# A change to a kernel

A Trainium2 kernel in raw Bass. Each change is traced through the code before it is run; then its result is given, and at the end why.

## The inputs

From the reference program:

~~~python
kernel_name = 'mk_xattn_ffn_d2_seqx_r4_46dfd6'
~~~

The reference program's inputs, by name, type and shape:

~~~text
x: float32 [2, 1024, 256]
ctx_768: float32 [2, 77, 192]
L0_xattn_Wq: float32 [256, 1024]
L0_xattn_Wk: float32 [192, 1024]
L0_xattn_Wv: float32 [192, 1024]
L0_xattn_Wo: float32 [1024, 256]
L0_xattn_bo: float32 [256]
L0_xattn_q_down: float32 [256, 32]
L0_xattn_q_up: float32 [32, 1024]
L0_xattn_q_alpha: float32 [1]
L0_xattn_k_down: float32 [192, 32]
L0_xattn_k_up: float32 [32, 1024]
L0_xattn_k_alpha: float32 [1]
L0_xattn_v_down: float32 [192, 32]
L0_xattn_v_up: float32 [32, 1024]
L0_xattn_v_alpha: float32 [1]
L0_xattn_o_down: float32 [1024, 32]
L0_xattn_o_up: float32 [32, 256]
L0_xattn_o_alpha: float32 [1]
L0_xattn_Wk_ipa: float32 [192, 1024]
L0_xattn_Wv_ipa: float32 [192, 1024]
L0_ffn_Wr1: float32 [256, 64]
L0_ffn_br1: float32 [64]
L0_ffn_Wr2: float32 [64, 8]
L0_ffn_br2: float32 [8]
L0_ffn_Ws1: float32 [256, 1024]
L0_ffn_bs1: float32 [1024]
L0_ffn_Ws2: float32 [1024, 256]
L0_ffn_bs2: float32 [256]
L0_ffn_We1: float32 [8, 256, 1024]
L0_ffn_be1: float32 [8, 1024]
L0_ffn_We2: float32 [8, 1024, 256]
L0_ffn_be2: float32 [8, 256]
L1_xattn_Wq: float32 [256, 256]
L1_xattn_bq: float32 [256]
L1_xattn_Wk: float32 [256, 192]
L1_xattn_bk: float32 [256]
L1_xattn_Wv: float32 [256, 192]
L1_xattn_bv: float32 [256]
L1_xattn_Wo: float32 [256, 256]
L1_xattn_bo: float32 [256]
L1_ffn_router_w: float32 [256, 8]
L1_ffn_w_in: float32 [8, 256, 256]
L1_ffn_b_in: float32 [8, 256]
L1_ffn_w_out: float32 [8, 256, 256]
L1_ffn_b_out: float32 [8, 256]
~~~

## The kernel

This version passes the check below. Parts that the changes do not touch are left out, as marked.

~~~python
import math
from contextlib import ExitStack
import concourse.bass as bass
from concourse import mybir
FP = mybir.dt.float32
FR = mybir.dt.float32r
I32 = mybir.dt.int32
ALU = mybir.AluOpType
ACT = mybir.ActivationFunctionType
AX = mybir.AxisListType
P = 128
NB, SEQ, D = 2, 1024, 256
TOK = NB * SEQ
NT = TOK // P
DK = D // P
KEYS, IPA, DC = 77, 4, 192
CP, CK = 96, 2
RANK = 32
E, TOPK = 8, 2
TOKEN, GATE, ROW = D, D + 1, D + 2
ST = 256
UNITS = (TOK * TOPK + E * (P - 1)) // P
SINGLES = E - 1
PAIRS = (UNITS - SINGLES) // 2
ROUTED = PAIRS + SINGLES
SLOTS = PAIRS * ST + (SINGLES + 1) * P
EPS = 1e-5
LOW = 32
SPLIT = LOW + 1
# ... lines 30 to 48 left out
LAYERS = [
# ... lines 50 to 55 left out
    def __init__(self, sync, tensor, gpsimd, vector, scalar, evacuated):
        self.sync, self.tensor, self.gpsimd, self.vector, self.scalar = sync, tensor, gpsimd, vector, scalar
        self.evacuated = evacuated
def run(nc, *stages):
    with nc.Block() as block:
        @block.sync
        def _(sp):
            for s in stages:
                s.sync(sp)
        @block.tensor
        def _(pe):
            for s in stages:
                s.tensor(pe)
        @block.gpsimd
        def _(pool):
            for s in stages:
                s.gpsimd(pool)
        @block.vector
        def _(dve):
            for s in stages:
                s.vector(dve)
        @block.scalar
        def _(act):
            for s in stages:
                s.scalar(act)
def stage_over(eng, before):
    if before:
        done, n = before.evacuated
        eng.wait_ge(done, n)
def wait(eng, sem, value):
    if not isinstance(value, int) or value > 0:
        eng.wait_ge(sem, value)
def one(ap, i):
    return ap[:, i:i + 1] if isinstance(i, int) else ap[:, bass.ds(i, 1)]
def product(nc, out, lhs, rhs, start, stop):
    (lh, ll), (rh, rl) = lhs, rhs
    nc.tensor.matmul(out, lh, rh, start=start, stop=False)
    nc.tensor.matmul(out, lh, rl, start=False, stop=False)
    return nc.tensor.matmul(out, ll, rh, start=False, stop=stop)
class Prepare:
    def __init__(self, nc, g, x, sem):
        self.nc, self.g, self.x = nc, g, x
        self.s_x, self.s_c, self.s_st = sem("prep_x_loaded"), sem("prep_const"), sem("prep_stats")
        self.s_zf = sem("prep_zero_tile")
    def load(self, sp):
        sp.dma_start(self.g.X[:], self.x.rearrange("(t p) d -> p t d", p=P)).then_inc(self.s_x, 16)
    def zero_slots(self, sp):
        rows = self.g.xs.rearrange("(a p) d -> p a d", p=P)
        sp.wait_ge(self.s_zf, 3)
        for a in range(0, rows.shape[1], 2):
            sp.dma_start(rows[:, a:a + 2, :], self.g.zero[:]).then_inc(self.g.s_zeroed, 16)
        for acc in self.g.acc[1:]:
            rows = acc[0:TOK].rearrange("(a p) d -> p a d", p=P)
            for a in range(0, NT, 2):
                sp.dma_start(rows[:, a:a + 2, :], self.g.zero[:, :, 0:D]).then_inc(self.g.s_zeroed, 16)
    def constants(self, pool):
        g, gp = self.g, self.nc.gpsimd
        gp.memset(g.ident[:], 0.0).then_inc(self.s_c, 1)
        gp.memset(g.before[:], 1.0).then_inc(self.s_c, 1)
        gp.memset(g.ones[:], 1.0).then_inc(self.s_c, 1)
        pool.wait_ge(self.s_c, 3)
        gp.affine_select(out=g.ident[:], in_=g.ident[:], compare_op=ALU.not_equal, fill=1.0,
                         base=0, pattern=[[-1, P]], channel_multiplier=1).then_inc(self.s_c, 1)
# ... lines 119 to 130 left out
    def ones(self, dve):
        dve.wait_ge(self.s_c, 8)
        self.nc.vector.tensor_copy(self.g.ones_r[:], self.g.ones[:]).then_inc(self.s_st, 1)
    def tile_statistics(self, dve, t):
        if t == 0:
            dve.wait_ge(self.s_x, 16)
        self.nc.vector.bn_stats(self.g.stats[:, t, :], self.g.X[:, t, :]).then_inc(self.s_st, 1)
    def statistics(self, dve):
        g, v = self.g, self.nc.vector
        dve.wait_ge(self.s_st, 1 + NT)
        for t in range(NT):
            last = v.bn_aggr(g.mv[:, t, :], g.stats[:, t, :])
        last.then_inc(self.s_st, 1)
        dve.wait_ge(self.s_st, 2 + NT)
class InverseDeviation:
    def __init__(self, nc, g, sem, tag):
        self.nc, self.g = nc, g
        self.s_v, self.s_q, self.s_r = sem(tag + "_var_eps"), sem(tag + "_sqrt"), sem(tag + "_chain")
    def act(self, act):
        act.wait_ge(self.s_v, 1)
        self.nc.scalar.activation(self.g.sq[:], self.g.ve[:], ACT.Sqrt).then_inc(self.s_q, 1)
    def dve(self, dve):
        g, v, s_r = self.g, self.nc.vector, self.s_r
        v.tensor_scalar(g.ve[:], g.mv[:, :, 1], EPS, None, ALU.add).then_inc(self.s_v, 1)
        dve.wait_ge(self.s_q, 1)
        v.reciprocal(g.rstd[:], g.sq[:]).then_inc(s_r, 1)
# ... lines 157 to 165 left out
def first_setup(nc, ctx, own, g, L, w, sem, prepare):
    T = f"as{L.n}_"
# ... lines 168 to 179 left out
    HD = L.heads * dh
    NC = 2 * CK
    JB = NB * KEYS
    org = KEYS - IPA
    with ExitStack() as staged:
        raw = [staged.enter_context(nc.sbuf_tensor(T + name, [P, NC, HD], FP)) for name in ("wk", "wv")]
        rh, rl = (staged.enter_context(nc.sbuf_tensor(T + name, [P, 1, 2, NC, P], FR)) for name in ("wh0", "wl0"))
    g.Bh[L.n], g.Bl[L.n] = (own.enter_context(nc.sbuf_tensor(f"{name}{L.n}", [P, NB, L.chunks, D], FR)) for name in ("B_high", "B_low"))
    sb = lambda name, shape, dt=FP: ctx.enter_context(nc.sbuf_tensor(T + name, shape, dt))
    pb = lambda name, shape: ctx.enter_context(nc.psum_tensor(T + name, shape, FP))
# ... lines 190 to 214 left out
    def diagonal(gi, ks, vs):
        for hh in range(hp):
            rows, at = slice(dh * hh, dh * (hh + 1)), hh * KEYS
            for i, dst in enumerate((ks[rows, gi % 2, :, at:at + KEYS], vs[rows, :, at + off[gi]:at + off[gi] + KEYS])):
                yield dst, ps_kv[rows, gi % 2, i, 0:JB].rearrange("p (b j) -> p b j", b=NB)
    def sync(sp):
        for dst, src in small:
            sp.dma_start(dst[:], src).then_inc(s_c, 16)
        for i, s in enumerate(s_w):
            half = slice(i * HD // 2, (i + 1) * HD // 2)
            for dst, src in zip(raw, (w["wk"], w["wv"])):
                sp.dma_start(dst[:, :, half], src[:, :, half]).then_inc(s, 16)
            if i == 0:
                for dst, src in ranks:
# ... lines 229 to 233 left out
    def tensor(pe):
        def keys_values(gi):
            pe.wait_ge(s_wl, 2 * (gi + 1))
            wait(pe, s_bl, gi - 1)
            for i in range(2):
                for k in range(NC):
                    j = k + 1 if k else i
                    last = product(nc, ps_kv[:, gi % 2, i, 0:JB], (wh[gi % 2][:, 0, i, k, :], wl[gi % 2][:, 0, i, k, :]),
                                   (ch[:, j, :], cl[:, j, :]), k == 0, k == NC - 1)
            last.then_inc(s_kv, 1)
# ... lines 244 to 268 left out
        for i, (b, c0, nch) in enumerate(b_items):
# ... lines 270 to 279 left out
            last.then_inc(s_b, 1)
    def gpsimd(pool):
        gp = nc.gpsimd
        for zeros in (kh, kl, vh, vl):
# ... lines 284 to 288 left out
        for gi in range(G):
            for i in range(2):
                pool.wait_ge(s_wh, 2 * gi + i + 1)
                wait(pool, s_kv, gi - 1)
                gp.tensor_tensor(wl[gi % 2][:, 0, i], raw[i][:, :, cols(gi)], wh[gi % 2][:, 0, i], ALU.subtract).then_inc(s_wl, 1)
    def vector(dve):
# ... lines 295 to 299 left out
        v.memset(ci[:, :, :, 0:org], 0.0).then_inc(s_mask, 1)
        v.tensor_scalar(al[:], al[:], 1.0 / RANK, None, ALU.mult).then_inc(s_al, 1)
        def low_diagonal(gi):
            dve.wait_ge(s_bh, gi + 1)
            if gi == 0:
                dve.wait_ge(s_zero, 6)
            for (dst, src), (high, _) in zip(diagonal(gi, kl, vl), diagonal(gi, kh, vh)):
                last = v.tensor_tensor(dst, src, high, ALU.subtract)
            last.then_inc(s_bl, 1)
# ... lines 309 to 317 left out
        v.tensor_scalar(qd[:], qd[:], al[:, 0:1], None, ALU.mult)
        v.tensor_scalar(ou[:], ou[:], al[:, 3:4], None, ALU.mult).then_inc(s_al, 1)
        low_diagonal(0)
        prepare.ones(dve)
# ... lines 322 to 348 left out
        def high_w(gi):
            if gi % (G // 2) == 0:
                act.wait_ge(s_w[gi // (G // 2)], 32)
            wait(act, s_kv, gi - 1)
            for i in range(2):
                a.copy(wh[gi % 2][:, 0, i], raw[i][:, :, cols(gi)]).then_inc(s_wh, 1)
        def high_diagonal(gi):
            act.wait_ge(s_kv, gi + 1)
            wait(act, s_a, DK * (gi - 1))
            if gi == 0:
                act.wait_ge(s_zero, 6)
            for dst, src in diagonal(gi, kh, vh):
                last = a.copy(dst, src)
            last.then_inc(s_bh, 1)
# ... lines 363 to 393 left out
def attention_setup(nc, ctx, g, L, w, sem, prepare, before, early, after):
    T = f"as{L.n}_"
# ... lines 396 to 406 left out
    HD = L.heads * dh
    org = KEYS - IPA
    KA = min(DK, 512 // n)
    sb = lambda name, shape, dt=FP: ctx.enter_context(nc.sbuf_tensor(T + name, shape, dt))
    pb = lambda name, shape: ctx.enter_context(nc.psum_tensor(T + name, shape, FP))
# ... lines 412 to 447 left out
    def first_head(eng):
        keys = L.segments[0][1]
        eng.memset(head0[:, 0:keys], 1.0).then_inc(s_zero, 1)
        eng.memset(head0[:, keys:], 0.0).then_inc(s_zero, 1)
    def sync(sp):
        groups = () if early else ((loads, s_w), (loads_k, s_wk), (loads_v, s_wv), (loads_lq, s_lq), (loads_q, s_wq))
        for group, loaded in groups:
            for dst, src in group:
                sp.dma_start(dst[:], src).then_inc(loaded, 16)
        if prepare:
            prepare.load(sp)
        if prepare:
            prepare.zero_slots(sp)
        if before:
            before.sync(sp)
    n_u = 2
    def tensor(pe):
# ... lines 465 to 517 left out
        for i, (b, ch0, nch) in enumerate(b_items):
# ... lines 519 to 527 left out
            last.then_inc(s_b, 1)
    def gpsimd(pool):
        stage_over(pool, after)
        if prepare:
            prepare.constants(pool)
        if L.lora:
            nc.gpsimd.memset(kbd[:], 0.0).then_inc(s_zero, 1)
            first_head(nc.gpsimd)
        if early:
            nc.gpsimd.memset(g.row[:].bitcast(FP), 0.0).then_inc(s_row, 1)
    def vector(dve):
# ... lines 539 to 543 left out
        if L.lora:
            dve.wait_ge(s_w, 16 * n_w)
            nc.vector.memset(c[:, :, :, org:], 0.0).then_inc(s_mask, 1)
            nc.vector.memset(ci[:, :, :, 0:org], 0.0).then_inc(s_mask, 1)
            nc.vector.tensor_scalar(al[:], al[:], 1.0 / RANK, None, ALU.mult).then_inc(s_al, 1)
            nc.vector.memset(vbd[:], 0.0).then_inc(s_zero, 1)
            prepare.ones(dve)
            dve.wait_ge(s_al, 1)
            dve.wait_ge(s_lq, 16 * len(loads_lq))
            nc.vector.tensor_scalar(qd[:], qd[:], al[:, 0:1], None, ALU.mult)
            nc.vector.tensor_scalar(ou[:], ou[:], al[:, 3:4], None, ALU.mult).then_inc(s_al, 1)
        dve.wait_ge(s_zero, 4)
        def block_diagonal(gi):
# ... lines 557 to 569 left out
        def add_tile():
            if added[0] < NT:
                if before:
                    before.add(dve, added[0])
                else:
                    prepare.tile_statistics(dve, added[0])
                added[0] += 1
# ... lines 577 to 642 left out
def attention(nc, ctx, g, L, sem, after):
    T = f"at{L.n}_"
    s_xn, s_xt, s_xhi, s_xlo = sem(T + "xn"), sem(T + "x_transposed"), sem(T + "x_high"), sem(T + "x_low")
# ... lines 646 to 649 left out
    H, NS, CH = L.heads, len(L.segments), L.chunks
    sb = lambda name, shape, dt=FP: ctx.enter_context(nc.sbuf_tensor(T + name, shape, dt))
    pb = lambda name, shape: ctx.enter_context(nc.psum_tensor(T + name, shape, FP))
    xn = sb("xn", [P, 2, D])
# ... lines 654 to 663 left out
    NK, HB = L.banks, H // L.banks
# ... lines 665 to 671 left out
    def steps(eng, body, cuts):
        for lo, hi in cuts:
            if hi - lo < 4:
                for t in range(lo, hi):
                    body(t, t % 2)
            else:
                with eng.Fori(lo, hi - 1, 2) as i:
                    body(i, lo % 2)
                    body(i + 1, (lo + 1) % 2)
    def tensor(pe):
        stage_over(pe, after)
        def transpose_x(t, q):
            wait(pe, s_xn, t + 1)
            wait(pe, s_xlo, t)
            for k in range(DK):
                last = nc.tensor.transpose(ps_x[:, k * P:(k + 1) * P], xn[:, q, k * P:(k + 1) * P], g.ident[:])
            last.then_inc(s_xt, 1)
# ... lines 689 to 730 left out
    def vector(dve):
        stage_over(dve, after)
        def normalise(t, q):
            if isinstance(t, int) and t < 2:
                pass
            else:
                wait(dve, s_xt, t - 1)
            nc.vector.tensor_scalar(xn[:, q:q + 1, :], one(g.X, t), one(g.mv[:, :, 0], t), one(g.rstd, t),
                                    ALU.subtract, ALU.mult).then_inc(s_xn, 1)
        def low_x(t, q):
            wait(dve, s_xhi, t + 1)
            nc.vector.tensor_tensor(xl[:, q], ps_x[:, 0:D].rearrange("p (k t) -> p k t", k=DK), xh[:, q],
                                    ALU.subtract).then_inc(s_xlo, 1)
        def step(t, q):
# ... lines 745 to 748 left out
            if L.by_head and (not static or t + 1 < NT):
                wait(dve, s_exp, t + 1)
                nc.vector.tensor_reduce(maxima[:, :, :, 0:1], scores, AX.X, ALU.max).then_inc(s_mx, 1)
                wait(dve, s_mx, t + 2)
                nc.vector.tensor_scalar(mx[:], mx[:], -L.scale, None, ALU.mult).then_inc(s_sub, 1)
            elif not static or t + 1 < NT:
                for i, (j0, j1) in enumerate(L.segments):
# ... lines 756 to 788 left out
        def aggregate(t0):
            for t in range(t0, t0 + 4):
                nc.vector.bn_aggr(g.mv[:, t, :], g.stats[:, t, :]).then_inc(s_aggr, 1)
# ... lines 792 to 799 left out
    def scalar(act):
        stage_over(act, after)
        def high_x(t, q):
            wait(act, s_xt, t + 1)
            wait(act, s_s, t - 1)
            nc.scalar.copy(xh[:, q], ps_x[:, 0:D].rearrange("p (k t) -> p k t", k=DK)).then_inc(s_xhi, 1)
# ... lines 806 to 827 left out
        nc.scalar.preload_act_table(ACT.Sqrt)
    def gpsimd(pool):
        stage_over(pool, after)
        def step(t, q):
            wait(pool, s_inv, t + 1)
            e = pr[:, q, 0:L.cols].rearrange("p (h j) -> p h j", h=H)
            for i, (j0, j1) in enumerate(L.segments):
                last = nc.gpsimd.tensor_tensor(e[:, :, j0:j1], e[:, :, j0:j1],
                                               inv[:, :, i:i + 1].to_broadcast([P, H, j1 - j0]), ALU.mult)
            last.then_inc(s_pn, 1)
        with pool.Fori(0, NT - 1, 2) as i:
            step(i, 0)
            step(i + 1, 1)
    return Stage(lambda sp: None, tensor, gpsimd, vector, scalar, (s_res, NT))
def allocate(nc, ctx, sem):
    sb = lambda name, shape, dt=FP: ctx.enter_context(nc.sbuf_tensor(name, shape, dt))
# ... lines 844 to 847 left out
    g.ident, g.before, g.ones = sb("ident", [P, P]), sb("before", [P, P]), sb("ones", [P, P])
# ... lines 849 to 853 left out
    g.xs = nc.dram_tensor("slots_in", [SLOTS, ROW], FP, kind="Internal").ap()
    g.acc = [nc.dram_tensor(f"accumulated{a}", [TOK + P, D], FP, kind="Internal").ap() for a in range(ST // P)]
    g.Ah, g.Al, g.Bh, g.Bl = {}, {}, {}, {}
    return g
def attention_operands(nc, ctx, g, L):
    sb = lambda name, shape: ctx.enter_context(nc.sbuf_tensor(f"{name}{L.n}", shape, FR))
    g.Ah[L.n], g.Al[L.n] = sb("A_high", [P, NB, DK, L.cols]), sb("A_low", [P, NB, DK, L.cols])
    if not L.lora:
        g.Bh[L.n], g.Bl[L.n] = sb("B_high", [P, NB, L.chunks, D]), sb("B_low", [P, NB, L.chunks, D])
        g.row = sb("row", [P, NB, L.cols])
class Chain:
    def __init__(self, nc, sem, T):
        self.nc, self.sem, self.done = nc, sem(T + "chain"), 0
    def link(self, dve, ins):
        self.done += 1
        ins.then_inc(self.sem, 1)
        dve.wait_ge(self.sem, self.done)
    def prefix(self, dve, bufs, n):
        v, src, to, d = self.nc.vector, bufs[0], 1, 1
        while d < n:
            dst = bufs[to]
            self.link(dve, v.tensor_copy(dst[:, 0:d, :], src[:, 0:d, :]))
            self.link(dve, v.tensor_tensor(dst[:, d:n, :], src[:, d:n, :], src[:, 0:n - d, :], ALU.add))
            src, to, d = dst, 3 - to, 2 * d
        return src
# ... lines 879 to 887 left out
    def choose(p, best, idx, is_it):
        link(v.tensor_reduce(best[:], p[:], AX.X, ALU.max))
        link(v.tensor_tensor(b.eq[:], p[:], e8(best), ALU.is_equal))
        link(v.scalar_tensor_tensor(out=b.tmp[:], in0=b.eq[:], scalar=-float(E), in1=b.far[:], op0=ALU.mult, op1=ALU.add))
        link(v.tensor_reduce(idx[:], b.tmp[:], AX.X, ALU.min))
        link(v.tensor_tensor(is_it[:], g.iota_e[:], e8(idx), ALU.is_equal))
# ... lines 894 to 896 left out
class Dense:
    CT = 4
    def __init__(self, nc, ctx, g, L, w, sem):
        self.nc, self.g, self.L, self.w, self.sem = nc, g, L, w, sem
        T = self.T = "d_"
        sb = lambda name, shape, dt=FP: ctx.enter_context(nc.sbuf_tensor(T + name, shape, dt))
        self.NC, self.NE, self.W = NT // self.CT, E, DK * L.hid
        C = self.CT * P
# ... lines 905 to 914 left out
    def load(self, sp, e):
        q = e % 2
        wait(sp, self.s_w1l, e - 1)
        sp.dma_start(self.w1s[:, q, :], self.w["w1"][e]).then_inc(self.s_w1d[q], 16)
        wait(sp, self.s_w2l, e - 1)
        sp.dma_start(self.w2s[:, q, :], self.w["w2"][e]).then_inc(self.s_w2d[q], 16)
        wait(sp, self.s_h, self.L.m1 * self.NC * (e - 1))
        sp.dma_start(self.b1s[:, q, :], self.w["b1"][e]).then_inc(self.s_b1d[q], 16)
    def high_w1(self, act, e, q):
        act.wait_ge(self.s_w1d[q], 8 * e + (8 if q else 16))
        self.nc.scalar.copy(self.w1h[:, q, :], self.w1s[:, q, :]).then_inc(self.s_w1h, 1)
    def high_w2(self, act, e, q):
        act.wait_ge(self.s_w2d[q], 8 * e + (8 if q else 16))
        self.nc.scalar.copy(self.w2h[:, q, :], self.w2s[:, q, :]).then_inc(self.s_w2h, 1)
    def low_w1(self, dve, e, q):
        dve.wait_ge(self.s_w1h, e + 1)
        self.nc.vector.tensor_tensor(self.w1l[:, q, :], self.w1s[:, q, :], self.w1h[:, q, :],
                                     ALU.subtract).then_inc(self.s_w1l, 1)
    def low_w2(self, dve, e, q):
        dve.wait_ge(self.s_w2h, e + 1)
        self.nc.vector.tensor_tensor(self.w2l[:, q, :], self.w2s[:, q, :], self.w2h[:, q, :],
                                     ALU.subtract).then_inc(self.s_w2l, 1)
    def prepare(self):
        nc, g, sem, T, CT, NC = self.nc, self.g, self.sem, self.T, self.CT, self.NC
        C = CT * P
        xh, xl, ex = self.xh, self.xl, self.ex
        deviation = InverseDeviation(nc, g, sem, T + "ln")
        s_w, s_rh, s_rl = sem(T + "router_loaded"), sem(T + "router_high"), sem(T + "router_low")
        s_xn, s_t = sem(T + "xn"), sem(T + "transposed")
        s_xh, s_xl = sem(T + "x_high"), sem(T + "x_low")
        s_r, s_rc, s_lg, s_mx, s_sh = (sem(T + n) for n in ("logits_t", "logits_t_copied", "logits", "max", "shifted"))
        with ExitStack() as ctx:
            sb = lambda name, shape, dt=FP: ctx.enter_context(nc.sbuf_tensor(T + name, shape, dt))
            pb = lambda name, shape: ctx.enter_context(nc.psum_tensor(T + name, shape, FP))
            xn = sb("xn", [P, NT, D])
            rt, rh, rl = sb("router", [P, DK, E]), sb("router_h", [P, DK, E], FR), sb("router_l", [P, DK, E], FR)
            lt, mx, sh = sb("logits_t", [E, 2, C]), sb("mx", [P, NT, 1]), sb("sh", [P, NT, E])
            ps_x = pb("ps_x", [P, 2, DK, C])
            ps_r, ps_l = pb("ps_r", [E, 2, C]), pb("ps_l", [P, NT, E])
            with nc.Block() as block:
                @block.sync
                def _(sp):
                    sp.dma_start(rt[:], self.w["r"]).then_inc(s_w, 16)
                    for e in range(2):
                        self.load(sp, e)
                    sp.dma_start(self.b2d[:], self.w["b2d"]).then_inc(self.s_b, 16)
                @block.tensor
                def _(pe):
                    def transpose(c):
                        pe.wait_ge(s_xn, CT * (c + 1))
                        wait(pe, s_xl, c - 1)
                        for k in range(DK):
                            for a in range(CT):
                                last = nc.tensor.transpose(ps_x[:, c % 2, k, a * P:(a + 1) * P],
                                                           xn[:, c * CT + a, k * P:(k + 1) * P], g.ident[:])
                        last.then_inc(s_t, 1)
                    def tokens_first(c):
                        pe.wait_ge(s_rc, c + 1)
                        for a in range(CT):
                            last = nc.tensor.transpose(ps_l[:, c * CT + a, :], lt[:, c % 2, a * P:(a + 1) * P], g.ident[0:E, 0:E])
                        last.then_inc(s_lg, 1)
# ... lines 976 to 1009 left out
                def _(dve):
                    v = nc.vector
                    deviation.dve(dve)
                    def normalise(c):
                        for t in range(c * CT, (c + 1) * CT):
                            v.tensor_scalar(xn[:, t, :], g.X[:, t, :], g.mv[:, t, 0:1], g.rstd[:, t:t + 1],
                                            ALU.subtract, ALU.mult).then_inc(s_xn, 1)
                    normalise(0)
# ... lines 1018 to 1033 left out
    def run(self, out):
        nc, g, L, sem, T, CT, NC = self.nc, self.g, self.L, self.sem, self.T, self.CT, self.NC
        C, M1 = CT * P, L.m1
        PAIR = 2 * NC
# ... lines 1038 to 1044 left out
        with ExitStack() as ctx:
            sb = lambda name, shape, dt=FP: ctx.enter_context(nc.sbuf_tensor(T + name, shape, dt))
            pb = lambda name, shape: ctx.enter_context(nc.psum_tensor(T + name, shape, FP))
# ... lines 1048 to 1054 left out
            def steps(eng, body):
                for r in range(PAIR):
                    body(0, r)
                with eng.Fori(1, E // 2 - 1) as i:
                    for r in range(PAIR):
                        body(i, r)
                for r in range(PAIR + 1):
                    body(E // 2 - 1, r)
            with nc.Block() as block:
                @block.sync
                def _(sp):
                    for e in range(2, E):
                        self.load(sp, e)
                    for t in range(NT):
                        sp.wait_ge(s_x, (E - 1) * NT + t + 1)
                        sp.dma_start(out[t * P:(t + 1) * P, :], g.X[:, t, :]).then_inc(s_out, 16)
                    sp.wait_ge(s_out, 16 * NT)
                @block.tensor
                def _(pe):
                    def bias(c, o):
                        if c == 0:
                            pe.wait_ge(self.s_b, 16)
                            pe.wait_ge(s_wtt_sb, 1)
                        pe.wait_ge(s_x, CT * (c + 1))
                        rows = slice(CT * E * c, CT * E * (c + 1))
                        for a in range(0, CT, 2):
                            last = nc.tensor.matmul(ps_o[:, o, a:a + 2, :], wtt[rows, :], b2d[rows, a:a + 2, :], start=True, stop=True)
                        last.then_inc(s_bias, 1)
                    def body(i, r):
                        q, half = r % 2, r // NC % 2
                        first_pair = isinstance(i, int) and i == 0
                        if first_pair and r == 2:
# ... lines 1087 to 1090 left out
                        if r < PAIR:
                            if r % NC == 0:
                                pe.wait_ge(self.s_w1l, 2 * i + half + 1)
                            cs = slice(r % NC * C, (r % NC + 1) * C)
                            for m in range(M1):
                                if not first_pair or r >= 2:
                                    pe.wait_ge(s_h, M1 * PAIR * i + M1 * (r - 2) + m + 1)
                                for k in range(DK):
                                    ws = slice(k * L.hid + m * P, k * L.hid + (m + 1) * P)
                                    last = product(nc, ps_h[:, q, m, :], (self.w1h[:, half, ws], self.w1l[:, half, ws]),
                                                   (xh[:, k, cs], xl[:, k, cs]), k == 0, k == DK - 1)
                                last.then_inc(s_m1, 1)
                        if not first_pair or r >= 1:
                            half = (r - 1) // NC % 2
                            if (r - 1) % NC == 0:
                                pe.wait_ge(self.s_w2l, 2 * i + half + 1)
                            pe.wait_ge(s_hl, M1 * PAIR * i + M1 * r)
                            if first_pair and r == 2:
# ... lines 1109 to 1111 left out
                            for a in range(CT):
                                if a % 2 == 0 and (not first_pair or r >= 3):
                                    pe.wait_ge(s_x, CT * PAIR * i + CT * (r - 3) + a + 2)
                                for m in range(M1):
                                    ts, ds = slice(a * P, (a + 1) * P), slice(m * D, (m + 1) * D)
                                    last = product(nc, ps_o[:, 1 - q, a, :], (hh[:, 1 - q, m, ts], hl[:, 1 - q, m, ts]),
                                                   (self.w2h[:, half, ds], self.w2l[:, half, ds]), m == 0, m == M1 - 1)
                                if a % 2 == 1:
                                    last.then_inc(s_m2, 1)
                    steps(pe, body)
                @block.scalar
                def _(act):
                    def body(i, r):
# ... lines 1125 to 1133 left out
                        for m in range(M1):
# ... lines 1135 to 1142 left out
                            nc.scalar.copy(hh[:, q, m, :], hf[:, q, m, :]).then_inc(s_hh, 1)
                        half = 1 - r // NC
                        if not (last_pair and r >= NC):
                            if r % NC == 1:
                                if not first_pair or r >= NC:
                                    act.wait_ge(s_m1, M1 * PAIR * i + M1 * (r - 1))
                                self.high_w1(act, 2 * i + r // NC + 1, half)
                            if r % NC == 2:
                                if not first_pair or r >= NC:
                                    act.wait_ge(s_m2, 2 * PAIR * i + 2 * (r - 2))
                                self.high_w2(act, 2 * i + r // NC + 1, half)
                    nc.scalar.preload_act_table(L.func)
                    steps(act, body)
                @block.vector
                def _(dve):
# ... lines 1158 to 1162 left out
                    def body(i, r):
# ... lines 1164 to 1190 left out
                        if r < PAIR and not (last_pair and r >= NC):
                            half = 1 - r // NC
                            if r % NC == 1:
                                self.low_w1(dve, 2 * i + r // NC + 1, half)
                            if r % NC == 2:
                                self.low_w2(dve, 2 * i + r // NC + 1, half)
                    steps(dve, body)
class Route:
    def __init__(self, nc, ctx, g, m, L, w, sem):
        self.nc, self.g, self.m, self.L, self.w, self.sem = nc, g, m, L, w, sem
        T = self.T = f"r{L.n}_"
        sb = lambda name, shape, dt=FP: ctx.enter_context(nc.sbuf_tensor(T + name, shape, dt))
# ... lines 1203 to 1214 left out
        self.tile_e = sb("tile_e", [1, ROUTED, 1])
        self.gates = sb("gates", [P, TOPK, NT])
        self.chain = Chain(nc, sem, T)
        self.s_ex, self.s_cnt, self.s_ct = sem(T + "exp"), sem(T + "choices"), sem(T + "counted")
        self.s_sf, self.s_ed, self.s_num = sem(T + "gate_difference"), sem(T + "gate_exp"), sem(T + "numbered")
        self.s_k, self.s_eid = sem(T + "slots"), sem(T + "tile_experts")
        self.s_w, self.s_xn, self.s_t = sem(T + "weights"), sem(T + "xn"), sem(T + "transposed")
        self.s_xt = [sem(f"{T}x_copied{k}") for k in range(DK)]
        self.s_r1, self.s_relu, self.s_lg = sem(T + "hidden"), sem(T + "relu"), sem(T + "logits")
# ... lines 1224 to 1226 left out
    CT, RH = 4, D // 4
    def staging(self, nc):
        T, CT, RH = self.T, self.CT, self.RH
        with ExitStack() as ctx:
            sb = lambda name, shape: ctx.enter_context(nc.sbuf_tensor(T + name, shape, FP))
            self.xt = sb("xt", [P, 2, DK, CT * P])
            self.r1, self.rb1, self.r2, self.rb2 = sb("r1", [P, DK, RH]), sb("rb1", [RH, 1]), sb("r2", [RH, E]), sb("rb2", [P, 1, E])
            self.hid, self.lg = sb("hid", [RH, 2, CT * P]), sb("biased_logits", [P, NT, E])
    def results(self, ps_x, ps_r, ps_l):
        self.ps_x, self.ps_r, self.ps_l = ps_x, ps_r, ps_l
    def sync(self, sp):
        w = self.w
        for dst, src in ((self.r1[:], w["r1"]), (self.rb1[:], w["rb1"]), (self.r2[:], w["r2"]),
                         (self.rb2[:, 0, :], w["rb2"].to_broadcast([P, E]))):
            sp.dma_start(dst, src).then_inc(self.s_w, 16)
    def gpsimd(self, pool):
        self.nc.gpsimd.iota(self.m.xn[:, :, TOKEN:GATE], pattern=[[P, NT], [1, 1]], base=0, channel_multiplier=1,
                            allow_small_or_imprecise_dtypes=True).then_inc(self.s_ids, 1)
        pool.wait_ge(self.s_ids, 1)
    def tensor(self, pe, between):
        nc, g, m, CT = self.nc, self.g, self.m, self.CT
        chunks = NT // CT
        def transpose(c):
            pe.wait_ge(self.s_xn, CT * (c + 1))
            for k in range(DK):
                wait(pe, self.s_xt[k], c - 1)
            for k in range(DK):
                for a in range(CT):
                    last = nc.tensor.transpose(self.ps_x[:, c % 2, k, a * P:(a + 1) * P],
                                               m.xn[:, c * CT + a, k * P:(k + 1) * P], g.ident[:])
            last.then_inc(self.s_t, 1)
        def second(c):
            pe.wait_ge(self.s_relu, c + 1)
            for a in range(CT):
                last = nc.tensor.matmul(self.ps_l[:, c * CT + a, :], self.hid[:, c % 2, a * P:(a + 1) * P], self.r2[:],
                                        start=True, stop=True)
            last.then_inc(self.s_lg, 1)
# ... lines 1264 to 1296 left out
    def vector(self, dve, between):
# ... lines 1298 to 1300 left out
        def normalise(c):
            for t in range(c * CT, (c + 1) * CT):
                v.tensor_scalar(m.xn[:, t, 0:D], g.X[:, t, :], g.mv[:, t, 0:1], g.rstd[:, t:t + 1],
                                ALU.subtract, ALU.mult).then_inc(self.s_xn, 1)
        normalise(0)
# ... lines 1306 to 1319 left out
    def choose(self, dve):
        v, g, link = self.nc.vector, self.g, self.chain.link
        top_two(self.nc, g, dve, self.chain, self)
        link(dve, v.tensor_tensor(self.both[:], self.is1[:], self.is2[:], ALU.add))
        v.tensor_tensor(self.sf[:], self.p2[:], self.p1[:], ALU.subtract).then_inc(self.s_sf, 1)
    def gate(self, act):
        act.wait_ge(self.s_sf, 1)
        self.nc.scalar.activation(self.ed[:], self.sf[:], ACT.Exp, scale=1.0 / TOPK).then_inc(self.s_ed, 1)
    def count(self, pe, ps_c):
        pe.wait_ge(self.s_sf, 1)
        self.nc.tensor.matmul(ps_c[:, 0], self.g.before[:], self.both[:], start=True, stop=True)
        self.nc.tensor.matmul(ps_c[:, 1], self.g.ones[:], self.both[:], start=True, stop=True).then_inc(self.s_ct, 1)
    def number(self, dve, ps_c):
        v, g, m, c = self.nc.vector, self.g, self.m, self.chain
        link = c.link
        dve.wait_ge(self.s_ed, 1)
        link(dve, v.tensor_scalar(self.sf[:], self.ed[:], 1.0, None, ALU.add))
        link(dve, v.reciprocal(self.gates[:, 0, :], self.sf[:, :, 0]))
        link(dve, v.tensor_tensor(self.gates[:, 1, :], self.gates[:, 0, :], self.ed[:, :, 0], ALU.mult))
        link(dve, v.tensor_copy(m.xn[:, :, GATE], self.gates[:, 0, :]))
        dve.wait_ge(self.s_ct, 1)
        run = (self.pro2, self.eq, self.tmp)
# ... lines 1342 to 1349 left out
    def slots(self, dve):
# ... lines 1351 to 1357 left out
        link(dve, v.tensor_scalar(room[:], up[:], -1.0, float(PAIRS), ALU.mult, ALU.add))
        link(dve, v.scalar_tensor_tensor(out=room[:], in0=room[:], scalar=0.0, in1=pairs[:], op0=ALU.max, op1=ALU.min))
        link(dve, v.scalar_tensor_tensor(out=single[:], in0=room[:], scalar=-2.0, in1=units[:], op0=ALU.mult, op1=ALU.add))
        link(dve, v.tensor_scalar(thr[:], room[:], float(ST), None, ALU.mult))
        link(dve, v.tensor_scalar(up[:], up[:], float(ST), None, ALU.mult))
        ends_s = c.prefix(dve, (single, self.single_a, self.single_b), E)
        link(dve, v.tensor_tensor(down[:], ends_s[:], single[:], ALU.subtract))
        link(dve, v.tensor_scalar(down[:], down[:], -float(P), float(PAIRS * ST + SINGLES * P - 1), ALU.mult, ALU.add))
        link(dve, v.tensor_tensor(down[:], down[:], thr[:], ALU.add))
        row = lambda a: a[:].rearrange("p e a -> p a e").to_broadcast([P, NT, E])
        link(dve, v.tensor_tensor(self.eq[:], self.slot[:], row(thr), ALU.is_lt))
        link(dve, v.tensor_tensor(self.pro[:], self.slot[:], row(up), ALU.add))
        link(dve, v.tensor_tensor(self.pro2[:], row(down), self.slot[:], ALU.subtract))
        link(dve, v.tensor_tensor(self.pro[:], self.pro[:], self.pro2[:], ALU.subtract))
        link(dve, v.tensor_tensor(self.pro[:], self.pro[:], self.eq[:], ALU.mult))
        link(dve, v.tensor_tensor(self.slot[:], self.pro[:], self.pro2[:], ALU.add))
        for i, is_it in enumerate((self.is1, self.is2)):
            link(dve, v.tensor_tensor(self.tmp[:], self.slot[:], is_it[:], ALU.mult))
            link(dve, v.tensor_reduce(self.mx[:], self.tmp[:], AX.X, ALU.add))
            v.tensor_copy(m.slots[:, i, :], self.mx[:, :, 0]).then_inc(self.s_k, 1)
        tiles = lambda a, n: a[0:1].rearrange("p e a -> p a e").to_broadcast([1, n, E])
        link(dve, v.tensor_tensor(past_p, tiles(ends_p, PAIRS), g.iota_tile[0:1, 0:PAIRS], ALU.is_le))
        link(dve, v.tensor_tensor(past_s, tiles(ends_s, SINGLES), g.iota_tile[0:1, PAIRS:], ALU.add))
        link(dve, v.tensor_scalar(past_s, past_s, float(ROUTED - 1), None, ALU.is_le))
        v.tensor_reduce(tile_e[:, 0:PAIRS], past_p, AX.X, ALU.add)
        link(dve, v.tensor_reduce(tile_e[:, PAIRS:], past_s, AX.X, ALU.add))
        link(dve, v.tensor_scalar(tile_e[:], tile_e[:], float(E - 1), None, ALU.min))
        v.tensor_copy(m.eid[:, L.sh_tiles:L.tiles], tile_e[:, :, 0]).then_inc(self.s_eid, 1)
        dve.wait_ge(self.s_eid, 1)
def scatter(nc, g, m, router, pool, s_gate):
    pool.wait_ge(g.s_zeroed, 16 * (SLOTS // P // 2 + (ST // P - 1) * NT // 2))
    for i in range(TOPK):
        pool.wait_ge(router.s_k, i + 1)
        if i:
            pool.wait_ge(m.s_sc, 16 * NT * i)
            nc.gpsimd.tensor_copy(m.xn[:, :, GATE], router.gates[:, i, :]).then_inc(s_gate, 1)
            pool.wait_ge(s_gate, i)
        for t in range(NT):
            nc.gpsimd.indirect_dma_start(
                out=g.xs, out_offset=bass.IndirectOffsetOnAxis(ap=m.slots[:, i, t:t + 1], axis=0),
                in_=m.xn[:, t, :], in_offset=None).then_inc(m.s_sc, 16)
def experts(nc, ctx, g, m, L, w, sem, router, idle, early):
    T = f"e{L.n}_"
    s_w1d, s_w2d, s_xl = ([sem(f"{T}{n}_loaded{q}") for q in range(2)] for n in ("w1", "w2", "x"))
    s_b1, s_b2 = sem(T + "b1_loaded"), sem(T + "b2_loaded")
    s_st = m.s_st = [sem(f"{T}stored{q}") for q in range(2)]
    s_w1h, s_w1l, s_w2h, s_w2l = sem(T + "w1_high"), sem(T + "w1_low"), sem(T + "w2_high"), sem(T + "w2_low")
    s_tr, s_xh, s_xlo = sem(T + "x_transposed"), sem(T + "x_high"), sem(T + "x_low")
    s_m1, s_h, s_hh, s_hl = sem(T + "first"), sem(T + "hidden"), sem(T + "hidden_high"), sem(T + "hidden_low")
    s_m2, s_ev, s_sx = sem(T + "second"), sem(T + "evacuated"), sem(T + "shared_added")
    s_acc, s_ys, s_gate = sem(T + "shared_stored"), sem(T + "scaled"), sem(T + "second_gates")
    yo, token, gate = m.yo, m.token, m.gate
    M1, J = L.m1, L.tiles
    MG = 2 if M1 > 2 else 1
    MP = M1 // MG
    W1 = DK * L.hid
    NE = w["w1"].shape[0]
    slots_h = min(4, 2 * MP)
    sb = lambda name, shape, dt=FP: ctx.enter_context(nc.sbuf_tensor(T + name, shape, dt))
    pb = lambda name, shape: ctx.enter_context(nc.psum_tensor(T + name, shape, FP))
    w1s, w2s = sb("w1s", [P, 2, W1]), sb("w2s", [P, 2, W1])
    w1h, w1l = sb("w1h", [P, 2, W1], FR), sb("w1l", [P, 2, W1], FR)
    w2h, w2l = sb("w2h", [P, 2, W1], FR), sb("w2l", [P, 2, W1], FR)
    xin = sb("xin", [P, 2, ST // P, ROW])
    xh, xl = sb("xh", [P, 2, DK, ST], FR), sb("xl", [P, 2, DK, ST], FR)
    b1s, b2s = sb("b1s", [P, NE, M1]), sb("b2s", [P, NE, D])
    router.staging(nc)
    hf = sb("hf", [P, M1, ST])
    hh, hl = sb("hh", [P, 2, M1, ST], FR), sb("hl", [P, 2, M1, ST], FR)
    ps_x = pb("ps_x", [P, 2, DK, ST])
    ps_h = pb("ps_h", [P, 4, 2, ST])
# ... lines 1429 to 1435 left out
    S = L.sh_tiles
    ROWS = ST // P
    arrived = lambda n, q: 8 * n + (8 if q else 16)
    unit = lambda j: j - (S - 1)
    FIRST = S + PAIRS
    rows_of = lambda j: 1 if isinstance(j, int) and j >= FIRST else ROWS
    def stored(n):
        return 16 * sum(rows_of(S + i) for i in range(n % 2, n + 1, 2)) if isinstance(n, int) else None
    m.stored = stored
    rows_in = lambda j, q: arrived(j - S, q)
# ... lines 1446 to 1458 left out
    def is_shared(j, shared):
        return j < S if isinstance(j, int) else shared
    def expert(eng, j, shared):
        if is_shared(j, shared):
            return slice(E, E + 1)
        return bass.ds(eng.value_load(one(m.eid[0:1, :], j), min_val=0, max_val=NE - 1), 1)
    def high_w1(act, u, q):
        wait(act, s_w1d[q], arrived(u, q))
        nc.scalar.copy(w1h[:, q, :], w1s[:, q, :]).then_inc(s_w1h, 1)
    def low_w1(dve, u, q):
        wait(dve, s_w1h, u + 1)
        nc.vector.tensor_tensor(w1l[:, q, :], w1s[:, q, :], w1h[:, q, :], ALU.subtract).then_inc(s_w1l, 1)
    def high_w2(dve, u, q):
        wait(dve, s_w2d[q], arrived(u, q))
        nc.vector.tensor_copy(w2h[:, q, :], w2s[:, q, :]).then_inc(s_w2h, 1)
    def low_w2(dve, u, q):
        wait(dve, s_w2h, u + 1)
        nc.vector.tensor_tensor(w2l[:, q, :], w2s[:, q, :], w2h[:, q, :], ALU.subtract).then_inc(s_w2l, 1)
    def high_x(act, j, q):
        wait(act, s_tr, j + 1)
        n = P * rows_of(j)
        nc.scalar.copy(xh[:, q, :, 0:n], ps_x[:, q, :, 0:n]).then_inc(s_xh, 1)
    def low_x(dve, j, q):
        wait(dve, s_xh, j + 1)
        n = P * rows_of(j)
        nc.vector.tensor_tensor(xl[:, q, :, 0:n], ps_x[:, q, :, 0:n], xh[:, q, :, 0:n], ALU.subtract).then_inc(s_xlo, 1)
    def gpsimd(pool):
        router.gpsimd(pool)
        scatter(nc, g, m, router, pool, s_gate)
        for h in idle:
            pool.sem_clear(h)
        pool.wait_ge(s_acc, 16 * S)
        for n in range(ROUTED):
            q = n % 2
            pool.wait_ge(s_ys, n + 1)
            if n:
                pool.wait_ge(s_st[1 - q], stored(n - 1))
            for a in range(rows_of(S + n)):
                nc.gpsimd.indirect_dma_start(
                    out=g.acc[a], out_offset=bass.IndirectOffsetOnAxis(ap=token[:, n, a:a + 1], axis=0),
                    in_=yo[:, q, a, :], in_offset=None, compute_op=ALU.add).then_inc(s_st[q], 16)
    def sync(sp):
        def load_w1(e, u, q):
            sp.dma_start(w1s[:, q, :], w["w1"][e].rearrange("a p n -> p (a n)")).then_inc(s_w1d[q], 16)
        def load_w2(e, u, q):
            sp.dma_start(w2s[:, q, :], w["w2"][e].rearrange("a p n -> p (a n)")).then_inc(s_w2d[q], 16)
        def step(j, q):
            static = isinstance(j, int)
            if not static or j < J:
                e = expert(sp, j, False)
                wait(sp, s_w1l, unit(j) - 1)
                load_w1(e, unit(j), 1 - q)
                wait(sp, s_xlo, j - 1)
                if static and j == S:
                    sp.wait_ge(m.s_sc, 16 * NT * TOPK)
                if rows_of(j) == 1:
                    r0 = PAIRS * ST + (j - FIRST) * P
                    sp.dma_start(xin[:, q, 0, :], g.xs[r0:r0 + P, :]).then_inc(s_xl[q], 16)
                else:
                    rows = g.xs.rearrange("(j a p) d -> j p a d", p=P, a=ROWS)
                    rows = rows[j - S] if static else rows[bass.ds(j - S, 1)].rearrange("j p a d -> p (j a) d")
                    sp.dma_start(xin[:, q], rows).then_inc(s_xl[q], 16)
            if not static or S < j <= J:
                e = expert(sp, j - 1, False)
                wait(sp, s_w2l, unit(j - 1) - 1)
                load_w2(e, unit(j - 1), q)
        router.sync(sp)
        load_w1(slice(E, E + 1), 0, 0)
        load_w2(slice(E, E + 1), 0, 0)
        sp.dma_start(b1s[:], w["b1"].rearrange("e p m -> p e m")).then_inc(s_b1, 16)
        sp.dma_start(b2s[:], w["b2"].rearrange("(a e) d -> a e d", a=1).to_broadcast([P, NE, D])).then_inc(s_b2, 16)
        sp.wait_ge(router.s_eid, 1)
        step(S, S % 2)
        early.load(sp)
        steps(sp, step, S + 1, J + 1, (S + 3, FIRST - 1))
    def tensor(pe):
        def make(shared):
            def step(j, q):
                static = isinstance(j, int)
                if not static or j + 1 < J:
                    direct = static and j + 1 < S
                    if direct:
                        pe.wait_ge(router.s_xn, ROWS * (j + 2))
                    else:
                        wait(pe, s_xl[1 - q], rows_in(j + 1, 1 - q))
# ... lines 1544 to 1546 left out
                    for k in range(DK):
                        for a in range(rows_of(j + 1)):
                            ks = slice(k * P, (k + 1) * P)
                            src = m.xn[:, ROWS * (j + 1) + a, ks] if direct else xin[:, 1 - q, a, ks]
                            last = nc.tensor.transpose(ps_x[:, 1 - q, k, a * P:(a + 1) * P], src, g.ident[:])
                    last.then_inc(s_tr, 1)
# ... lines 1553 to 1632 left out
        def between(eng, c):
            if c == 1:
                high_w1(eng, 0, 0)
            if c == 2:
                high_x(eng, 0, 0)
# ... lines 1638 to 1695 left out
        def between(eng, c):
            if c == 1:
                low_w1(eng, 0, 0)
            if c == 2:
                high_w2(eng, 0, 0)
                low_x(eng, 0, 0)
            if c == 3:
                low_w2(eng, 0, 0)
# ... lines 1704 to 1708 left out
class Reload:
    PARTS = 4
    def __init__(self, nc, ctx, g, m, L, sem):
        self.nc, self.g, self.m = nc, g, m
        T = f"l{L.n}_"
        self.s_x = [sem(f"{T}x_loaded{i}") for i in range(self.PARTS)]
        self.s_bn, self.s_sum = sem(T + "bn"), sem(T + "summed")
        self.other = ctx.enter_context(nc.sbuf_tensor(T + "other", [P, NT, D], FP))
    def sync(self, sp):
        for n in (ROUTED - 2, ROUTED - 1):
            sp.wait_ge(self.m.s_st[n % 2], self.m.stored(n))
        each = NT // self.PARTS
        for i, s in enumerate(self.s_x):
            ts = slice(i * each, (i + 1) * each)
            for acc, to in zip(self.g.acc, (self.g.X, self.other)):
                sp.dma_start(to[:, ts, :], acc[0:TOK].rearrange("(t p) d -> p t d", p=P)[:, ts, :]).then_inc(s, 16)
    def add(self, dve, t):
        each = NT // self.PARTS
        if t % each == 0:
            dve.wait_ge(self.s_x[t // each], 32)
        x = self.g.X[:, t, :]
        self.nc.vector.tensor_tensor(x, x, self.other[:, t, :], ALU.add).then_inc(self.s_sum, 1)
        dve.wait_ge(self.s_sum, t + 1)
        self.nc.vector.bn_stats(self.g.stats[:, t, :], x).then_inc(self.s_bn, 1)
    def statistics(self, dve):
        dve.wait_ge(self.s_bn, NT)
        for t in range(NT):
            last = self.nc.vector.bn_aggr(self.g.mv[:, t, :], self.g.stats[:, t, :])
        last.then_inc(self.s_bn, 1)
        dve.wait_ge(self.s_bn, NT + 1)
class Early:
    def __init__(self, space, w):
        HD = LAYERS[1].heads * LAYERS[1].dh
        G = LAYERS[1].groups
# ... lines 1743 to 1752 left out
    def semaphores(self, sem):
        self.s_w, self.s_wk, self.s_wv, self.s_wq = (sem("early_" + n) for n in ("ctx", "wk", "wv", "wq_wo"))
    def load(self, sp):
        for names, loaded in ((("ctx",), self.s_w), (("wk", "bk"), self.s_wk), (("wv", "bv"), self.s_wv),
                              (("wq", "wo", "bo", "bq"), self.s_wq)):
            for name in names:
                sp.dma_start(self.tiles[name][:], self.w[name]).then_inc(loaded, 16)
def build(nc, t, out):
    with ExitStack() as ctx:
        handles = []
        def sem(name):
            handles.append(nc.alloc_semaphore(name=name))
            return handles[-1]
        g = allocate(nc, ctx, sem)
        part = lambda p: {k[len(p):]: a for k, a in t.items() if k.startswith(p)}
        weights = lambda L: {**part(f"a{L.n}_"), "ctx": t["ctx"]}
        def attend(own, L, prepare, before, early, after):
            with ExitStack() as setup:
                if L.lora:
                    first = first_setup(nc, setup, own, g, L, weights(L), sem, prepare)
                else:
                    first = attention_setup(nc, setup, g, L, weights(L), sem, prepare, before, early, after)
            return first, attention(nc, own, g, L, sem, first)
        L0, L1 = LAYERS
        with ExitStack() as own:
            attention_operands(nc, own, g, L0)
            run(nc, *attend(own, L0, Prepare(nc, g, t["x"], sem), None, None, None))
        m = Shared()
        sb = lambda name, shape, dt=FP: ctx.enter_context(nc.sbuf_tensor(f"m{L0.n}_{name}", shape, dt))
        m.slots, m.eid = sb("slots", [P, TOPK, NT], I32), sb("tile_expert", [1, L0.tiles + 1], I32)
        m.token, m.gate = sb("token", [P, ROUTED, ST // P], I32), sb("gate", [P, ROUTED, ST // P])
        m.space = sb("xn", [P, NT * ROW])
        m.yo = sb("yo", [P, 2, ST // P, D])
        m.xn = m.space[:].rearrange("p (t d) -> p t d", t=NT)
        early = Early(m.space, weights(L1))
        idle = [h for h in handles if h is not g.s_zeroed]
        early.semaphores(sem)
        m.s_sc = sem(f"m{L0.n}_scattered")
        with ExitStack() as mix:
            w = part(f"m{L0.n}_")
            router = Route(nc, mix, g, m, L0, w, sem)
            mixture = experts(nc, mix, g, m, L0, w, sem, router, idle, early)
        with ExitStack() as own:
            attention_operands(nc, own, g, L1)
            before = Reload(nc, own, g, m, L1, sem)
            run(nc, mixture, *attend(own, L1, None, before, early, mixture))
        for h in idle:
            nc.release_semaphore(h)
        with ExitStack() as last:
            dense = Dense(nc, last, g, L1, part(f"m{L1.n}_"), sem)
            dense.prepare()
            dense.run(out)
def host_layouts(inputs):
    import numpy as np
    c = np.ascontiguousarray
    f = {k: np.asarray(v) for k, v in inputs.items()}
    out = {"x": c(f["x"].reshape(TOK, D))}
    out["ctx"] = c(f["ctx_768"].transpose(2, 0, 1).reshape(CK, CP, NB, KEYS).transpose(1, 0, 2, 3))
    rows = lambda a, p: c(a.reshape(a.shape[0] // p, p, a.shape[1]).transpose(1, 0, 2))
    def stacked(main, ipa, up):
        a = np.zeros((P, 2 * CK, main.shape[1]), main.dtype)
        a[0:CP, 0:CK], a[0:CP, CK:] = rows(main, CP), rows(ipa, CP)
        a[CP:P, 0] = up
        return a
    a0 = lambda k: f["L0_xattn_" + k]
    a1 = lambda k: f["L1_xattn_" + k]
    out.update({
        "a0_wk": stacked(a0("Wk"), a0("Wk_ipa"), a0("k_up")), "a0_wv": stacked(a0("Wv"), a0("Wv_ipa"), a0("v_up")),
        "a0_wq": rows(a0("Wq").T, P), "a0_wo": rows(a0("Wo"), P), "a0_bo": c(a0("bo")[None, :]),
        "a0_kd": rows(a0("k_down"), CP), "a0_vd": rows(a0("v_down"), CP),
        "a0_qu": c(a0("q_up")), "a0_qd": c(a0("q_down").T),
        "a0_od": c(a0("o_down").T), "a0_ou": c(a0("o_up")),
        "a0_alphas": c(np.concatenate([a0(k + "_alpha") for k in "qkvo"])[None, :]),
        "a1_wk": rows(a1("Wk").T, CP), "a1_wv": rows(a1("Wv").T, CP),
        "a1_wq": rows(a1("Wq"), P), "a1_wo": rows(a1("Wo").T, P), "a1_bo": c(a1("bo")[None, :]),
        "a1_bq": c(a1("bq").reshape(-1, P).T), "a1_bk": c(a1("bk").reshape(-1, P).T), "a1_bv": c(a1("bv").reshape(-1, P).T),
    })
    def experts(p, w1, b1, w2, b2):
        n, _, hid = w1.shape
        out[p + "w1"] = c(w1.reshape(n, DK, P, hid).transpose(0, 2, 1, 3).reshape(n, P, -1))
        out[p + "b1"] = c(b1.reshape(n, hid // P, P).transpose(0, 2, 1))
        out[p + "w2"] = c(w2.reshape(n, hid // P, P, D).transpose(0, 2, 1, 3).reshape(n, P, -1))
        out[p + "b2"] = c(b2)
    m0 = lambda k: f["L0_ffn_" + k]
    m1 = lambda k: f["L1_ffn_" + k]
    with_shared = lambda e, s: np.concatenate([e, s[None]], axis=0)
    experts("m0_", *(with_shared(m0(e), m0(one)) for e, one in (("We1", "Ws1"), ("be1", "bs1"), ("We2", "Ws2"), ("be2", "bs2"))))
    experts("m1_", m1("w_in"), m1("b_in"), m1("w_out"), m1("b_out"))
# ... lines 1841 to 1845 left out
    out.update({
        "m0_r1": rows(m0("Wr1"), P), "m0_rb1": c(m0("br1")[:, None]), "m0_r2": c(m0("Wr2")), "m0_rb2": c(m0("br2")[None, :]),
        "m1_r": rows(m1("router_w"), P),
    })
    return out
def kernel(**inputs):
    import concourse.bacc as _bacc
    from concourse.bass_utils import run_bass_kernel_spmd as _run
    nc = _bacc.Bacc("TRN2", target_bir_lowering=False, num_devices=1)
    arrays, aps = {}, {}
    for name, a in host_layouts(inputs).items():
        arrays[f"in_{name}"] = a
        aps[name] = nc.dram_tensor(f"in_{name}", a.shape, mybir.dt.from_np(a.dtype), kind="ExternalInput").ap()
    out = nc.dram_tensor("out", (TOK, D), FP, kind="ExternalOutput").ap()
    build(nc, aps, out)
    r = _run(nc, [arrays], core_ids=[0])
    return r.results[0]["out"].reshape(NB, SEQ, D)
~~~

## The check

Each version is built for the chip and then run in the instruction-level simulator with its race detector on. The run must end, and the outputs must be finite and agree with the reference within bounds. A version can fail by a data race, a semaphore race, a deadlock, NaN or inf, wrong values, a read of memory that it has not written, or a refusal by the build. The simulator fills memory that was never written with NaN and refuses most reads of bytes that still belong to an earlier tile.

## Change 1, to the kernel above

~~~diff
--- before.py
+++ after.py
@@ -1385,17 +1385,21 @@
         v.tensor_copy(m.eid[:, L.sh_tiles:L.tiles], tile_e[:, :, 0]).then_inc(self.s_eid, 1)
         dve.wait_ge(self.s_eid, 1)
 def scatter(nc, g, m, router, pool, s_gate):
+    landed = lambda i, t: 16 * (NT // 2 * i + t // 2 + 1)
     pool.wait_ge(g.s_zeroed, 16 * (SLOTS // P // 2 + (ST // P - 1) * NT // 2))
     for i in range(TOPK):
         pool.wait_ge(router.s_k, i + 1)
         if i:
-            pool.wait_ge(m.s_sc, 16 * NT * i)
+            for q in range(2):
+                pool.wait_ge(m.s_sc[q], landed(i - 1, NT - 2 + q))
             nc.gpsimd.tensor_copy(m.xn[:, :, GATE], router.gates[:, i, :]).then_inc(s_gate, 1)
             pool.wait_ge(s_gate, i)
         for t in range(NT):
+            if t >= 2:
+                pool.wait_ge(m.s_sc[t % 2], landed(i, t - 2))
             nc.gpsimd.indirect_dma_start(
                 out=g.xs, out_offset=bass.IndirectOffsetOnAxis(ap=m.slots[:, i, t:t + 1], axis=0),
-                in_=m.xn[:, t, :], in_offset=None).then_inc(m.s_sc, 16)
+                in_=m.xn[:, t, :], in_offset=None).then_inc(m.s_sc[t % 2], 16)
 def experts(nc, ctx, g, m, L, w, sem, router, idle, early):
     T = f"e{L.n}_"
     s_w1d, s_w2d, s_xl = ([sem(f"{T}{n}_loaded{q}") for q in range(2)] for n in ("w1", "w2", "x"))
@@ -1510,7 +1514,8 @@
                 load_w1(e, unit(j), 1 - q)
                 wait(sp, s_xlo, j - 1)
                 if static and j == S:
-                    sp.wait_ge(m.s_sc, 16 * NT * TOPK)
+                    for half in m.s_sc:
+                        sp.wait_ge(half, 16 * TOPK * NT // 2)
                 if rows_of(j) == 1:
                     r0 = PAIRS * ST + (j - FIRST) * P
                     sp.dma_start(xin[:, q, 0, :], g.xs[r0:r0 + P, :]).then_inc(s_xl[q], 16)
@@ -1787,7 +1792,7 @@
         early = Early(m.space, weights(L1))
         idle = [h for h in handles if h is not g.s_zeroed]
         early.semaphores(sem)
-        m.s_sc = sem(f"m{L0.n}_scattered")
+        m.s_sc = [sem(f"m{L0.n}_scattered{q}") for q in range(2)]
         with ExitStack() as mix:
             w = part(f"m{L0.n}_")
             router = Route(nc, mix, g, m, L0, w, sem)
~~~

### Trace

1. Hunks in order.
   - `scatter` gains `landed = lambda i, t: 16 * (NT // 2 * i + t // 2 + 1)`, an index formula.
   - Before the gate rewrite, one wait on `m.s_sc` becomes two waits, on `m.s_sc[0]` and `m.s_sc[1]`.
   - Inside the `t` loop a wait on `m.s_sc[t % 2]` is added for `t >= 2`, and the increment moves to `m.s_sc[t % 2]`. The DMA operands (`g.xs`, `m.slots`, `m.xn`) are unchanged.
   - `experts.sync`, at `j == S`: the single wait of `16 * NT * TOPK` becomes one wait per half.
   - `build`: `m.s_sc` becomes a list of two semaphores named `..._scattered0` and `..._scattered1`.
   - No buffer, PSUM bank or shape is touched.

2. Constants. `TOK = 2 * 1024 = 2048`, `NT = 16`, `NT // 2 = 8`, `TOPK = 2`. Each parity carries 8 scatters per choice, so 16 over both choices, at 16 per DMA: final value 256 on each semaphore. The old final value, 16 * 16 * 2 = 512, equals the sum of the two halves.

3. First trips, `i = 0`.
   - `t = 0` issues on half 0 with no wait, and `t = 1` issues on half 1 with no wait.
   - `t = 2` waits on half 0 for `landed(0, 0) = 16 * (0 + 0 + 1) = 16`. Only scatter 0 has been issued on it, so 16 means that scatter 0 landed in full.
   - `t = 3` waits on half 1 for `landed(0, 1) = 16`, which is scatter 1.
   - `t = 8` waits on half 0 for `landed(0, 6) = 16 * 4 = 64`. Scatters 0, 2, 4 and 6 give exactly 64.
   - `t = 15` waits on half 1 for `landed(0, 13) = 16 * 7 = 112`. Scatters 1 to 13 odd are seven, giving 112.
   
   No wait asks for an increment from a DMA that is issued later on the queue, so the Pool queue cannot block itself here.

4. The turn to `i = 1`. The waits are `landed(0, 14) = 16 * 8 = 128` on half 0 and `landed(0, 15) = 16 * 8 = 128` on half 1. Eight scatters per half have been issued, so 128 is reachable and is the full count. Could one half miss an earlier scatter of `i = 0`? Each scatter on a half was issued only after its predecessor's full count, so 128 covers all eight. Both together cover all 16 tiles.

5. The gate rewrite. `nc.gpsimd.tensor_copy(m.xn[:, :, GATE], router.gates[:, i, :])` writes one column of every tile that the first round's DMAs read. Step 4's two waits stand immediately before it on the Pool queue, so no source read is outstanding. After it, `pool.wait_ge(s_gate, i)` with `i = 1` holds the second round until the copy completes. That wait is kept by the diff, and it is needed: the Trainium skill's GPSIMD page says that consecutive Pool instructions are no barrier between the Q7 cores.

6. Second round. `t = 0` and `t = 1` go without a wait, but both halves stood at 128 from step 4. `t = 2` waits for `landed(1, 0) = 16 * 9 = 144` on half 0: 128 plus scatter 0 of this round. `t = 9` waits for `landed(1, 7) = 16 * (8 + 3 + 1) = 192` on half 1: 128 plus the four odd scatters 1, 3, 5, 7, which is 64. `t = 15` waits for `landed(1, 13) = 16 * 15 = 240`, which is 128 + 7 * 16. The counts agree.

7. Can different increments meet one wait? The skill's DMA page warns that a semaphore shared by two DMAs in flight can reach a lower threshold by engine completions of the later DMA. Here scatter `t` on a half is issued only behind the full count of `t - 2` on that half, and scatter `t + 1` increments the other half. At most one DMA per semaphore is outstanding, so every intermediate threshold has one set of increments that can meet it. Two DMAs on different halves may finish in either order, and no wait assumes an order between halves.

8. Two scatters in flight at once both write `g.xs`. Do they conflict? Their rows come from `m.slots`, which numbers each token-choice; the earlier version had up to 16 in flight. The numbering lies partly in left-out lines of `number` and `slots`, but the change writes the same rows with less overlap. The zero fill is ordered by the unchanged wait on `g.s_zeroed`. The index column is ordered by `pool.wait_ge(router.s_k, i + 1)`, also unchanged.

9. The reader. `for half in m.s_sc: sp.wait_ge(half, 16 * TOPK * NT // 2)` evaluates left to right: 16 * 2 * 16 // 2 = 256. Each half ends at exactly 256. Is a path left that reads `g.xs` without these waits? The call `step(S, S % 2)` has an integer `j`, so `static and j == S` holds; the waits precede the first load of `xin`, and all later `steps(sp, step, S + 1, ...)` follow on the same SP queue.

10. Reuse of `m.space` by `Early`. `early.load(sp)` writes tiles built over `m.space`, the bytes that the scatters read as `m.xn`. It is called after `step(S, S % 2)`, hence after both 256 waits. Other readers, such as the direct transposes on the tensor engine, keep the unchanged `wait(sp, s_xlo, j - 1)` protection.

11. Deadlock across engines. The Pool's new waits depend only on DMAs already issued. SP's wait depends on Pool issuing all 32 scatters, which in turn needs `s_k` from the vector engine and `s_zeroed` from the earlier run. None of those need SP's later loads: SP stands after `router.s_eid`, which the vector engine raises after `s_k`. No cycle is added.

12. Clear and release. `idle = [h for h in handles if h is not g.s_zeroed]` is taken before the list is created, so neither half is cleared by `pool.sem_clear(h)` after `scatter`, nor released before Dense. One extra semaphore is allocated. The skill gives 256 per NeuronCore; a full total cannot be formed because many `sem` calls are left out, and the printed ones show no sign of standing at the last free one.

13. Names. `m.s_sc` is set before `experts` is called, and both printed users index or iterate the list. `q` in `scatter` and `half` in `step` collide with nothing printed. Whether a left-out line of `experts` names `m.s_sc` cannot be seen, and no verdict rests on that.

14. Weighing. No fault follows from the steps. The riskiest access is the overwrite of `m.xn[:, :, GATE]` while first-round scatters could still read it; `pool.wait_ge(m.s_sc[q], landed(i - 1, NT - 2 + q))`, 128 on both halves, closes it. The forecast is that the version builds, ends and gives the same values.

Verdict before the run: it passes the check (chance of passing: 93 in 100).

### Result

The version passed the check. It also gave the right result on a Trainium2 chip.

## Why change 1 passed

A near version failed with a semaphore race:

~~~text
SemaphoreRace: Pool (I-5503) waits for semaphore $158 m0_scattered >= 16, which can be met by Pool (I-5497) (incremented it to 16) and also by Pool (I-5500) (incremented it to 32): on hardware the wait may pass after either.
~~~

From that version to this one:

~~~diff
--- before.py
+++ after.py
@@ -1386,17 +1386,19 @@
         dve.wait_ge(self.s_eid, 1)
 def scatter(nc, g, m, router, pool, s_gate):
+    landed = lambda i, t: 16 * (NT // 2 * i + t // 2 + 1)
     pool.wait_ge(g.s_zeroed, 16 * (SLOTS // P // 2 + (ST // P - 1) * NT // 2))
     for i in range(TOPK):
         pool.wait_ge(router.s_k, i + 1)
         if i:
-            pool.wait_ge(m.s_sc, 16 * NT * i)
+            for q in range(2):
+                pool.wait_ge(m.s_sc[q], landed(i - 1, NT - 2 + q))
             nc.gpsimd.tensor_copy(m.xn[:, :, GATE], router.gates[:, i, :]).then_inc(s_gate, 1)
             pool.wait_ge(s_gate, i)
         for t in range(NT):
             if t >= 2:
-                pool.wait_ge(m.s_sc, 16 * (NT * i + t - 1))
+                pool.wait_ge(m.s_sc[t % 2], landed(i, t - 2))
             nc.gpsimd.indirect_dma_start(
                 out=g.xs, out_offset=bass.IndirectOffsetOnAxis(ap=m.slots[:, i, t:t + 1], axis=0),
-                in_=m.xn[:, t, :], in_offset=None).then_inc(m.s_sc, 16)
+                in_=m.xn[:, t, :], in_offset=None).then_inc(m.s_sc[t % 2], 16)
 def experts(nc, ctx, g, m, L, w, sem, router, idle, early):
     T = f"e{L.n}_"
@@ -1513,5 +1515,6 @@
                 wait(sp, s_xlo, j - 1)
                 if static and j == S:
-                    sp.wait_ge(m.s_sc, 16 * NT * TOPK)
+                    for half in m.s_sc:
+                        sp.wait_ge(half, 16 * TOPK * NT // 2)
                 if rows_of(j) == 1:
                     r0 = PAIRS * ST + (j - FIRST) * P
@@ -1790,5 +1793,5 @@
         idle = [h for h in handles if h is not g.s_zeroed]
         early.semaphores(sem)
-        m.s_sc = sem(f"m{L0.n}_scattered")
+        m.s_sc = [sem(f"m{L0.n}_scattered{q}") for q in range(2)]
         with ExitStack() as mix:
             w = part(f"m{L0.n}_")
~~~

The change throttles the scatters to two in flight: before issuing scatter `t`, Pool waits for scatter `t - 2`. That is safe only if each increment that the wait does not count is ordered after the wait or after the increments that it counts. `.then_inc(m.s_sc[t % 2], 16)` with `pool.wait_ge(m.s_sc[t % 2], landed(i, t - 2))` ensures it. On one half, scatter `t` is issued only after `t - 2` has landed in full, so one DMA at most is outstanding per semaphore. At `t = 2` half 0 can reach 16 only through scatter 0.

The near version kept one semaphore and waited `16 * (NT * i + t - 1)`, which is 16 at `i = 0, t = 2`. Scatters 0 and 1 were then both in flight on `m0_scattered`, and the message reports that its wait for `>= 16` can be met by Pool (I-5497) or Pool (I-5500), whose increments to 16 and to 32 are those of scatters 0 and 1. The skill's DMA page gives the same rule: one semaphore per in-flight slot, since a later DMA's engine increments can fill the count.

The gate rewrite and SP's read of `g.xs` stay ordered because both halves are awaited, at 128 each and 256 each.

The trace in hindsight. The forecast was right, and step 7 decided it: one outstanding DMA per semaphore, so one set of increments can meet each threshold. Recounted values hold: 16, 64 and 112 in the first round, 128 at the turn, 144, 192 and 240 in the second, 256 at the end. Step 10 credits `wait(sp, s_xlo, j - 1)` with more than it shows: at `j = S` it counts `S - 1` of the tiles, so it does not by itself cover the direct transposes of tile `S - 1`, and where the tiles of `Early` lie in `m.space` is left out; the change does not touch this. Step 14 names the gate overwrite as the riskiest access, while the near version's failure lay at the throttle wait that step 7 had already closed. Step 8 rested partly on left-out lines for the slot numbering, step 12 on an unformed semaphore total and step 13 on unseen uses of `m.s_sc`; the passing run settles these for the check, and the correct chip run agrees.

To carry over. When a change waits for one DMA while a later one is in flight, check that both do not increment the same semaphore, unless the later increment is ordered after the wait or after the increments that the wait counts, then recount each per-semaphore threshold, including the final waits of every reader.
